# A change to a kernel

A Trainium2 kernel in raw Bass. Each change is traced through the code before it is run; then its result is given, and at the end why.

## The inputs

From the reference program:

~~~python
kernel_name = 'mk_adaln_attn_ffn_d4_seqx_r8_a2a9c1'
~~~

The reference program's inputs, by name, type and shape:

~~~text
x: float32 [4, 256, 256]
fside_BxSxS_0: float32 [4, 256, 256]
cond_512: float32 [4, 64]
L0_cond_w: float32 [256]
L0_cond_u: float32 [256]
L0_attn_w_qkv: float32 [256, 768]
L0_attn_b_qkv: float32 [768]
L0_attn_w_out: float32 [256, 256]
L0_attn_b_out: float32 [256]
L0_cond2_w: float32 [256]
L0_cond2_u: float32 [256]
L0_ffn_gate_w: float32 [16, 256]
L0_ffn_w13: float32 [16, 352, 256]
L0_ffn_w2: float32 [16, 256, 176]
L0_ffn_sw13: float32 [704, 256]
L0_ffn_sw2: float32 [256, 352]
L1_cond_w: float32 [256]
L1_cond_u: float32 [256]
L1_attn_key: float32 [2, 256, 256]
L1_attn_value: float32 [2, 256, 256]
L1_attn_Wqkv: float32 [768, 256]
L1_attn_Wproj: float32 [256, 256]
L1_attn_bproj: float32 [256]
L1_cond2_w: float32 [256]
L1_cond2_u: float32 [256]
L1_ffn_router_w: float32 [8, 256]
L1_ffn_gate_w: float32 [8, 176, 256]
L1_ffn_up_w: float32 [8, 176, 256]
L1_ffn_down_w: float32 [8, 256, 176]
L2_cond_w: float32 [256]
L2_cond_u: float32 [256]
L2_attn_A: float32 [256, 64]
L2_attn_B: float32 [256, 64]
L2_attn_C_w: float32 [256, 256]
L2_attn_C_b: float32 [256]
L2_attn_D_w: float32 [256, 256]
L2_attn_D_b: float32 [256]
L2_attn_log_delta: float32 [256]
L2_cond2_w: float32 [256]
L2_cond2_u: float32 [256]
L2_ffn_w_gate: float32 [1024, 256]
L2_ffn_w_up: float32 [1024, 256]
L2_ffn_w_down: float32 [256, 1024]
L2_ffn_ln_weight: float32 [1024]
L3_cond_w: float32 [256]
L3_cond_u: float32 [256]
L3_attn_Wq: float32 [256, 512]
L3_attn_Wk: float32 [256, 256]
L3_attn_Wv: float32 [256, 256]
L3_attn_Wo: float32 [512, 256]
L3_cond2_w: float32 [256]
L3_cond2_u: float32 [256]
L3_ffn_Wg: float32 [8, 256, 256]
L3_ffn_Wu: float32 [8, 256, 256]
L3_ffn_Wd: float32 [8, 256, 256]
L3_ffn_Ga: float32 [2, 256, 64]
L3_ffn_Gb: float32 [2, 64, 256]
L3_ffn_Ua: float32 [2, 256, 64]
L3_ffn_Ub: float32 [2, 64, 256]
L3_ffn_Da: float32 [2, 256, 64]
L3_ffn_Db: float32 [2, 64, 256]
L3_ffn_Wr: float32 [256, 8]
L3_ffn_temperature: float32 [1]
~~~

## The kernel

This version passes the check below. Parts that the changes do not touch are left out, as marked.

~~~python
from contextlib import ExitStack
import numpy as np
import concourse.bass as bass
from concourse import mybir
F32 = mybir.dt.float32
F32R = mybir.dt.float32r
BF16 = mybir.dt.bfloat16
ALU = mybir.AluOpType
ACT = mybir.ActivationFunctionType
AX = mybir.AxisListType
P = 128
B, T, C = 4, 256, 256
N = B * T
KC = C // P
HALF = N // 2
HEADS, SLOT = 16, 32
GROUPS = HEADS * SLOT // P
# ... lines 18 to 34 left out
def build(nc, io, out):
    ctx = ExitStack()
    with ctx:
# ... lines 38 to 41 left out
        banks = ctx.enter_context(nc.psum_tensor("bank", [P, 8, 512], F32))
        bank = [banks[:, i, :] for i in range(8)]
# ... lines 44 to 111 left out
        qk = c_rows[:, :, :].rearrange("p a (b t) -> p (a b) t", t=T)
# ... lines 113 to 158 left out
        def scan_dve(dve, back, ch, o):
# ... lines 160 to 167 left out
            if o:
                y = wkv_y[:, ch, :, :].rearrange("p a b -> p (a b)")
                src = y if back else keyed[:, ch, b, :, :].rearrange("p a b -> p (a b)")
# ... lines 171 to 195 left out
        def inv_act(act, o):
            den, n = wkv_y[:, :, 1, :], 2 * by_ln(o)
            act.wait_ge(wkv_den, o + 1)
            act.activation(den, den, ACT.Relu, bias=floor_c[:, 0:1]).then_inc(wkv_inv, 1)
            act.wait_ge(wkv_inv, inv_at(o) + 1)
            act.wait_ge(wkv_ev, o + 1)
            act.activation(wkv_e[:, :, :], den, ACT.Ln, bias=floor_c[:, 1:2]).then_inc(wkv_ln, 1)
            act.wait_ge(wkv_ln, n - 1)
            act.activation(wkv_e[:, :, :], wkv_e[:, :, :], ACT.Exp, scale=-1.0).then_inc(wkv_ln, 1)
# ... lines 205 to 227 left out
        def scale_act(act, ch, o):
            n, b = UNITS[o]
            act.wait_ge(wkv_fwd, 2 * o + ch + 1)
            y = wkv_y[:, ch, :, 0:T - 1]
            act.activation(y, y, ACT.Identity, scale=keep[:, ch, n * B + b:n * B + b + 1]).then_inc(wkv_scaled, 1)
# ... lines 233 to 240 left out
        def exp_act(act, o):
            n, b = UNITS[o]
            if by_ln(o):
                if o:
                    act.wait_ge(g_done, o)
            else:
                act.wait_ge(wkv_ev, o)
            if o:
                act.wait_ge(setup_a, (6, 7, 9, 10)[b])
                for ch in range(KC):
                    last = side_exp_act(act, wkv_e[:, ch, :], ch, n, b)
            else:
                for ch in range(KC):
                    last = act.activation(wkv_e[:, ch, :], side[:, ch, b * T:b * T + T], ACT.Exp, bias=wu[:, 1, ch, n:n + 1])
            last.then_inc(wkv_exp, 1)
        def sum_pool(pool, o):
            pool.wait_ge(wkv_ev, o + 1)
            pool.tensor_tensor(wkv_num[:, :, :], wkv_num[:, :, :], wkv_y[:, :, 0, :], ALU.add).then_inc(wkv_summed, 1)
# ... lines 259 to 310 left out
        def setup_pool(pool):
# ... lines 312 to 335 left out
            for g in range(GROUPS):
                pool.memset(sum_cols[:, g, g::GROUPS], 1.0).then_inc(const_p, 1)
                split = sum_rows[:, g, :].rearrange("p (j d) -> p j d", d=SLOT)
                pool.affine_select(out=split, in_=split, compare_op=ALU.not_equal, fill=1.0, base=-g,
                                   pattern=[[-SLOT, P // SLOT], [0, SLOT]], channel_multiplier=1).then_inc(const_p, 1)
                split = sum_pick[:, g, g::GROUPS].rearrange("p (j i) -> p j i", j=P // SLOT)
                pool.affine_select(out=split, in_=split, compare_op=ALU.not_equal, fill=1.0, base=-16,
                                   pattern=[[-SLOT, P // SLOT], [0, SLOT // GROUPS]], channel_multiplier=1).then_inc(const_p, 1)
# ... lines 344 to 413 left out
        def setup_dve(dve):
# ... lines 415 to 444 left out
            dve.memset(v_sb[:, :, 16::SLOT], 1.0).then_inc(slot_v, 1)
            dve.tensor_reduce(slot_one[:, :], ident[:, 16::SLOT], AX.X, ALU.add).then_inc(slot_v, 1)
# ... lines 447 to 488 left out
        n_copied = sem("n_copied")
# ... lines 490 to 492 left out
        n_v_ready = sem("n_v_ready")
        n_scores = sem("n_scores")
        n_maxed = sem("n_maxed")
        n_turned = sem("n_turned")
        n_added = sem("n_added")
        n_scores_t = sem("n_scores_t")
# ... lines 499 to 503 left out
        n_inv = sem("n_inv")
        n_spread = sem("n_spread")
        n_normed = sem("n_normed")
        n_out = sem("n_out")
# ... lines 508 to 514 stand in the diff
                self.x_ready, self.x_value = x_ready, x_value
                self.first, self.causal = first, causal
                self.W = 384 if causal else 512
                self.p_t = [prob_mem[:, 4 * self.W * i:4 * self.W * i + 4 * self.W].rearrange("p (j k) -> p j k", j=4) for i in range(2)]
                self.keys = ((0, 0, 0), (1, P if causal else 0, T))
                self.queries = ((0, 0, P if causal else T), (1, P if causal else T, T))
                self.maxes = act_s[:, 0, :].rearrange("p (i h c) -> p i h c", i=2, h=2)
                self.inv = act_s[:, 1, 0:T]
                self.tanh = work[:, 2:4, :] if causal else prob_mem[:, 0:2 * N].rearrange("p (k t) -> p k t", k=KC)
            def mixed(self, b):
                return attn_t if self.causal else work[:, b, :].rearrange("p (g t) -> p g t", t=T)
            def proj_pe(self, pe, b, n):
                f = self.first + b
                if n == 0:
# ... lines 529 to 548 stand in the diff
                                       w_attn[:, kc, 2 * GROUPS * P:ATTN_COLS], start=(kc == 0), stop=(kc == KC - 1))
# ... lines 550 to 598 stand in the diff
                if self.causal:
                    pe.wait_ge(n_masked, 4 * f + g + 1)
                else:
                    pe.wait_ge(n_exp, 4 * f + g + 1)
                if g == 0:
                    pe.wait_ge(n_v_ready, f + 1)
# ... lines 605 to 607 left out
                for k, q0, at in self.keys:
                    for j in range(4):
                        v0 = (4 * g + j) * SLOT
                        mm = pe.matmul(bank[6][SLOT * j:SLOT * j + SLOT, g % 2 * T + q0:g % 2 * T + T], v_sb[:, k, v0:v0 + SLOT],
                                       p[:, j, at:at + T - q0], start=(k == 0), stop=(k == 1), tile_position=(0, SLOT * j))
                mm.then_inc(n_mixed, 1)
# ... lines 614 to 620 stand in the diff
            def spread_bank(self, b, half):
                return bank[6] if half and b + 1 == B else bank[7]
            def spread_pe(self, pe, b, half):
                f = self.first + b
                pe.wait_ge(n_inv, f + 1)
                if half and b + 1 < B:
                    pe.wait_ge(n_added, 4 * f + 7)
# ... lines 628 to 632 left out
            def out_pe(self, pe, b):
                if b == 0:
                    pe.wait_ge(attn_w["L0_out"], 16)
                pe.wait_ge(n_normed, 2 * b + 2)
                for m in range(KC):
                    for ch in range(GROUPS):
                        mm = pe.matmul(self.out_at(b, m), w_out[:, ch, m * P:m * P + P], attn_t[:, ch, :],
                                       start=(ch == 0), stop=(ch == GROUPS - 1))
                mm.then_inc(n_out, 1)
            def tanh_act(self, act):
                if not self.causal:
                    for half in range(2):
                        act.wait_ge(self.x_ready, self.x_value + 2 * half)
                        tok = slice(half * HALF, half * HALF + HALF)
                        act.activation(self.tanh[:, :, tok], x[:, :, tok], ACT.Tanh, scale=0.5).then_inc(n_tanh, 1)
                    act.preload_act_table_set("natural_log_exp_and_others")
            def inputs(self, b):
                return hb if self.causal else G[:, G_SLOT[self.gate], :, b * T:b * T + T]
            def heads_act(self, act, b, n):
                if self.causal:
                    return
                f, pair = self.first + b, self.PAIRS[n]
                act.wait_ge(n_proj, 4 * f + n + 1)
                if n < 2 and b:
# ... lines 657 to 663 stand in the diff
                    a = act.activation(dst, src.rearrange("p (g t) -> p g t", g=2), ACT.Identity, bias=slot_one[:, 0:1])
                a.then_inc(n_copied, 1)
            def exp_act(self, act, b, g):
                i = 4 * (self.first + b) + g
                act.wait_ge(n_scores_t, i + 1)
                if i >= 2:
                    act.wait_ge(n_mixed, i - 1)
                act.activation(self.p_t[g % 2], banks[:, 2:6, 0:self.W], ACT.Exp).then_inc(n_exp, 1)
            def ctx_act(self, act, b, half):
                f = self.first + b
                act.wait_ge(n_mixed, 4 * f + 2 * half + 2)
                if half == 0 and b and self.causal:
                    act.wait_ge(n_out, f)
                act.activation(self.mixed(b)[:, 2 * half:2 * half + 2, :], bank[6].rearrange("p (g t) -> p g t", g=2), ACT.Copy)\
                   .then_inc(n_ctx, 1)
            def scale_act(self, act, b, i, ch):
                if i < len(self.units[b]):
                    scale_act(act, ch, self.units[b][i])
            def units_exp_act(self, act, b, i):
                if i < len(self.units[b]):
                    exp_act(act, self.units[b][i])
            def inv_act(self, act, b, i):
                if i < len(self.units[b]):
                    decay_act(act, self.units[b][i] + 1)
                    inv_act(act, self.units[b][i])
            def scan_dve(self, dve, b, i, back, ch):
                if i < len(self.units[b]):
                    scan_dve(dve, back, ch, self.units[b][i])
# ... lines 692 to 697 left out
            def gate_dve(self, dve, b):
                g = G[:, G_SLOT[self.gate], :, b * T:b * T + T]
                dve.wait_ge(n_tanh, self.first // 2 + b // 2 + 1)
                dve.wait_ge(g_done, UNITS.index((self.gate, b)) + 1)
                if self.causal and b:
                    dve.wait_ge(n_vproj, b)
                dve.scalar_tensor_tensor(out=hb[:, :, :] if self.causal else g, in0=self.tanh[:, :, b * T:b * T + T], scalar=1.0,
                                         in1=g, op0=ALU.add, op1=ALU.mult).then_inc(n_gated, 1)
            def values_dve(self, dve, b):
                f = self.first + b
                dve.wait_ge(n_vproj, f + 1)
                if f:
                    dve.wait_ge(n_mixed, 4 * f)
                dst = v_sb[:, :, :].rearrange("p t (h s) -> p t h s", s=SLOT)[:, :, :, 0:16]
                src = bank[7].rearrange("p (t h e) -> p t h e", t=2, e=16)
                if self.causal:
                    for tt in range(2):
                        v = dve.tensor_tensor(dst[:, tt], src[:, tt], bias_v[:, :].rearrange("p (h e) -> p h e", e=16), ALU.add)
                else:
                    for tt in range(2):
                        v = dve.tensor_copy(dst[:, tt], src[:, tt])
                v.then_inc(n_v_ready, 1)
            def rope_dve(self, dve, b, n):
                if not self.causal:
                    return
                pair = self.PAIRS[n]
# ... lines 724 to 730 stand in the diff
                                                 in1=turn_tab[:, pair // 2, :], op0=ALU.add, op1=ALU.mult)
                r.then_inc(n_copied, 1)
            def turn_weights_pool(self, pool):
                pool.wait_ge(attn_w["L0"], 16)
                w = [w_attn[:, kc, 0:2 * GROUPS * P].rearrange("p (h s) -> p h s", s=SLOT) for kc in range(KC)]
# ... lines 736 to 744 left out
            def tables_dve(self, dve):
# ... lines 746 to 750 left out
                rows = ([0] * 21 + [16] * 8 + [0] * 3, [0] * 17 + [21] * 4 + [0] * 4 + [21] * 4 + [0] * 3)
                sines = work[:, 1, 0:2 * T].rearrange("p (i t) -> p i t", i=2)
                dve.wait_ge(slot_v, 3)
                dve.stream_shuffle(turn_rows[:, 0:1], slot_one[:, :], rows[0]).then_inc(n_tab, 1)
                for i in range(2):
                    dve.stream_shuffle(turn_bias[:, i, :], bias_attn[:, i * GROUPS:i * GROUPS + GROUPS], bias[i]).then_inc(n_tab, 1)
# ... lines 757 to 759 left out
                dve.stream_shuffle(turn_rows[:, 1:2], turn_rows[:, 0:1], rows[1]).then_inc(n_tab, 1)
# ... lines 761 to 767 left out
            def max_dve(self, dve, b, p):
                f, g = self.first + b, p // 2
# ... lines 770 to 773 left out
                to = self.maxes[:, g % 2, :, SLOT * j + 16:SLOT * j + 64:SLOT]
                if self.causal:
                    for q, at, keys in self.queries:
                        r = dve.tensor_reduce(to[:, q, :], banks[:, 0:2, at:at + keys], AX.X, ALU.max, negate=True)
                else:
                    r = dve.tensor_reduce(to.rearrange("p h i -> p i h"), banks[:, 0:2, :].rearrange("p i (h k) -> p i h k", h=2),
                                          AX.X, ALU.max, negate=True)
                r.then_inc(n_maxed, 1)
            def add_dve(self, dve, b, g):
                dve.wait_ge(n_turned, 4 * (self.first + b) + g + 1)
                q = qk[:, g, :]
                dve.tensor_tensor(q, bank[7][:, 0:T], q, ALU.add).then_inc(n_added, 1)
            def inv_dve(self, dve, b):
                dve.wait_ge(n_sums, self.first + b + 1)
                dve.reciprocal(self.inv, bank[7][:, 0:T]).then_inc(n_inv, 1)
            def norm_dve(self, dve, b, half):
                dve.wait_ge(n_spread, 2 * (self.first + b) + half + 1)
                m = self.mixed(b)[:, 2 * half:2 * half + 2, :]
                dve.tensor_tensor(m, self.spread_bank(b, half).rearrange("p (g t) -> p g t", g=2), m, ALU.mult).then_inc(n_normed, 1)
            def tail_dve(self, dve, b):
                dve.wait_ge(n_out, self.first + b + 1)
# ... lines 795 to 799 left out
            def mask_pool(self, pool, b, g):
                if not self.causal:
                    return
                pool.wait_ge(n_exp, 4 * b + g + 1)
                for at in (0, 2 * P):
                    p = self.p_t[g % 2][:, :, at:at + P]
                    m = pool.affine_select(out=p, in_=p, compare_op=ALU.is_ge, fill=0.0, base=0,
                                           pattern=[[0, 4], [1, P]], channel_multiplier=-1)
                m.then_inc(n_masked, 1)
            def pool(self, pool):
                if not self.causal:
                    pool.wait_ge(self.x_ready, self.x_value)
# ... lines 812 to 828 stand in the diff
        class CausalAttention(SoftmaxAttention):
            def pe(self, pe):
                pe.wait_ge(attn_w[self.name], 16)
                pe.wait_ge(const_p, CONSTS)
                pe.wait_ge(w_turned, 12)
                pe.wait_ge(n_zeroed, 1)
# ... lines 835 to 876 stand in the diff
                self.sums_pe(pe, B - 1)
                F0.gate_pe(pe, 0, 0)
                self.spread_pe(pe, B - 1, 0)
                F0.up_pe(pe, 0, 0)
                self.spread_pe(pe, B - 1, 1)
                F0.logits_pe(pe, 0)
                self.out_pe(pe, B - 1)
            def act(self, act):
# ... lines 885 to 917 stand in the diff
            def dve(self, dve):
                dve.wait_ge(misc_in, 16 * 3)
                dve.wait_ge(n_zeroed, 1)
                self.gate_dve(dve, 0)
                keys_dve(dve)
                self.tables_dve(dve)
                dve.wait_ge(n_tab, 11)
                self.rope_dve(dve, 0, 0)
# ... lines 926 to 969 stand in the diff
                self.inv_dve(dve, B - 1)
                self.norm_dve(dve, B - 1, 0)
                self.norm_dve(dve, B - 1, 1)
                F0.mul_dve(dve, 0, 0)
                F0.lo_dve(dve, 0, 0)
                self.tail_dve(dve, B - 1)
        class OpenAttention(SoftmaxAttention):
            def pe(self, pe):
                pe.wait_ge(attn_w[self.name], 32)
                pe.wait_ge(n_zeroed, 2)
# ... lines 980 to 1019 stand in the diff
                self.mix_pe(pe, B - 1, 3)
                self.sums_pe(pe, B - 1)
                self.out_pe(pe, 1, range(B - 1))
# ... lines 1023 to 1030 left out
            def out_pe(self, pe, tb, sources):
                if sources[0] == 0 and tb == 0:
                    pe.wait_ge(n_maxed, 8 * (self.first + B))
                if sources[-1] == B - 1:
                    pe.wait_ge(n_normed, 2 * (self.first + B) - 1 + tb // 2)
                else:
                    pe.wait_ge(n_normed, 2 * (self.first + B) - 2)
# ... lines 1038 to 1042 left out
                    mm.then_inc(n_out, 1)
            def act(self, act):
                self.tanh_act(act)
                self.heads_act(act, 0, 0)
# ... lines 1047 to 1080 stand in the diff
                gate_exps_act(act, 6, range(B))
                F1.tanh_act(act, 0)
            def dve(self, dve):
                dve.wait_ge(n_zeroed, 2)
                for b in range(B):
                    self.max_dve(dve, b, 0)
                    self.scan_dve(dve, b, 0, False, 0)
                    if b == 0:
# ... lines 1089 to 1118 stand in the diff
                    self.scan_dve(dve, b, 1, True, 1)
                    self.den_dve(dve, b, 1)
                    self.made_dve(dve, b, 1)
                self.inv_dve(dve, B - 1)
                self.norm_dve(dve, B - 1, 0)
                self.norm_dve(dve, B - 1, 1)
# ... lines 1125 to 1149 left out
        class CappedAttention:
            PAIRS = (0, 2, 1, 3)
            WIDE = 384
            def __init__(self, gate, made, x_ready, x_value):
                self.gate, self.made = gate, made
                self.x_ready, self.x_value = x_ready, x_value
                self.qk = (qk, h.rearrange("p k (a t) -> p (k a) t", t=T))
# ... lines 1157 to 1160 left out
            def values_pe(self, pe, b):
# ... lines 1162 to 1166 left out
                for tt in range(2):
                    for kc in range(KC):
                        mm = pe.matmul(bank[4][:, tt * C:tt * C + C], hb[:, kc, tt * P:tt * P + P],
                                       w_attn[:, kc, 2 * GROUPS * P:ATTN_COLS], start=(kc == 0), stop=(kc == KC - 1))
                mm.then_inc(c_vproj, 1)
            def heads_pe(self, pe, b, n):
                to = bank[4] if n == 2 else bank[5]
# ... lines 1174 to 1183 left out
                for g in range(2):
                    for kc in range(KC):
                        mm = pe.matmul(to[:, g * T:g * T + T], w_attn[:, kc, (self.at(n).start + g) * P:(self.at(n).start + g + 1) * P],
# ... lines 1187 to 1190 left out
            def scores_pe(self, pe, b, g):
                if g in (0, 2):
                    pe.wait_ge(c_rope, 12 * b + (8 if g == 0 else 12))
                if 4 * b + g:
                    pe.wait_ge(c_cap, 4 * b + g)
                m = self.qk[b % 2]
                for k, q0, at in self.KEYS:
                    for j in range(4):
                        rows = slice(SLOT * j, SLOT * j + SLOT)
                        mm = pe.matmul(bank[j][:, at:at + T - q0], m[rows, GROUPS + g // 2, k * P:k * P + P], m[rows, g, q0:T],
                                       start=True, stop=True, tile_position=(SLOT * j, 0))
                mm.then_inc(c_scores, 1)
            def mix_pe(self, pe, b, g):
# ... lines 1204 to 1212 left out
                for k, q0, at in self.KEYS:
                    for j in range(4):
                        rows, v0 = slice(SLOT * j, SLOT * j + SLOT), b % 2 * C + (4 * (g // 2) + j) * SLOT
                        pe.matmul(bank[6][rows, q0:T], v_sb[:, k, v0:v0 + SLOT], p[:, j, at:at + T - q0],
                                  start=(k == 0), stop=(k == 1), tile_position=(0, SLOT * j))
                for k, q0, at in self.KEYS:
                    for j in range(4):
                        rows = slice(SLOT * j, SLOT * j + SLOT)
# ... lines 1221 to 1278 left out
            def heads_act(self, act, b, n):
                act.wait_ge(c_proj, 3 * b + n + 1)
                if n == 0 and b >= 2:
                    act.wait_ge(c_scores, 4 * (b - 1))
                src = bank[4] if n == 2 else bank[5]
                act.activation(self.qk[b % 2][:, self.at(n), :], src.rearrange("p (g t) -> p g t", g=2), ACT.Copy)\
                   .then_inc(c_copied, 1)
            def exp_act(self, act, b, g):
                i = 4 * b + g
                p = self.p_t[i % 2]
                act.wait_ge(c_scores, i + 1)
                if i >= 2:
                    act.wait_ge(c_mixed, i - 1)
                act.activation(p, banks[:, 0:4, 0:self.WIDE], ACT.Tanh, scale=1.0 / (16.0 * CAP)).then_inc(c_cap, 1)
                act.wait_ge(c_cap, i + 1)
                act.activation(p, p, ACT.Exp, scale=CAP).then_inc(c_exp, 1)
            def ctx_act(self, act, b, g):
                act.wait_ge(c_mixed, 4 * b + g + 1)
                if g == 0 and b >= 2:
                    act.wait_ge(c_out, b - 1)
                act.activation(self.mixed[b % 2][:, g, :], bank[6][:, 0:T], ACT.Copy).then_inc(c_ctx, 1)
# ... lines 1300 to 1338 left out
            def values_dve(self, dve, b):
                dve.wait_ge(c_vproj, b + 1)
                if b >= 2:
                    dve.wait_ge(c_mixed, 4 * (b - 1))
                dve.tensor_copy(v_sb[:, :, b % 2 * C:b % 2 * C + C], bank[4].rearrange("p (t c) -> p t c", t=2)).then_inc(c_v_ready, 1)
            def rope_dve(self, dve, b, n):
                at = 12 * b + 4 * n
                dst = self.qk[b % 2][:, self.at(n), :]
# ... lines 1347 to 1353 left out
                dve.tensor_tensor(rope_b[:, :, :], dst, cos, ALU.mult).then_inc(c_rope, 1)
                dve.stream_shuffle(rope_a[:, :, :], dst, ROPE32).then_inc(c_rope, 1)
# ... lines 1356 to 1358 left out
                dve.tensor_tensor(dst, rope_a[:, :, :], rope_b[:, :, :], ALU.add).then_inc(c_rope, 1)
            def norm_dve(self, dve, b):
                dve.wait_ge(c_mixed, 4 * b + 4)
                dve.reciprocal(self.SUM_INV, bank[7][:, 0:T]).then_inc(c_inv, 1)
                dve.wait_ge(c_ctx, 4 * b + 4)
                for half in range(2):
                    dve.wait_ge(c_spread, 2 * b + half + 1)
                    m = self.mixed[b % 2][:, 2 * half:2 * half + 2, :]
                    dve.tensor_tensor(m, bank[4 + half].rearrange("p (g t) -> p g t", g=2), m, ALU.mult).then_inc(c_normed, 1)
# ... lines 1368 to 1444 left out
        class Experts:
            PERIOD = 10
            def __init__(self, name, gate, order, plain, experts, rows, units, unit_from, x_ready, x_value, route_at, sources, before, k):
# ... lines 1448 to 1453 left out
                self.tanh, self.gated, self.hi, self.lo, self.logits, self.c_turned, self.c_copied, self.c_out, self.x_done = ffn_sems
# ... lines 1455 to 1464 left out
                first = c_rows[:, 0, :].rearrange("p (k t) -> p k t", k=KC) if name == "L3" else h[:, :, 0:HALF]
# ... lines 1466 to 1495 left out
            def sp(self, sp):
# ... lines 1497 to 1501 left out
                if self.name == "L0":
                    sp.wait_ge(n_copied, 4 * B)
# ... lines 1504 to 1575 left out
            def turn_pe(self, pe):
                L, E = self, self.E
                if L.plain:
                    pe.wait_ge(L.act_lo, L.count(1, 0))
                pe.wait_ge(L.r_step, L.route_steps)
                for half in range(2):
                    for tt in range(4):
                        mm = pe.transpose(bank[L.turn_banks[half]][0:E, tt * P:tt * P + P],
                                          route[:, 0, (half * 4 + tt) * E:(half * 4 + tt + 1) * E], ident[:, :])
                    mm.then_inc(L.c_turned, 1)
# ... lines 1586 to 1760 left out
            def sum_pool(self, pool, p, half):
                unit, i, _ = self.at(p, half)
                if unit is not None and i == 8:
                    sum_pool(pool, unit)
# ... lines 1765 to 1844 left out
            def dve(self, dve):
# ... lines 1846 to 1885 left out
                for half in range(2):
                    dve.wait_ge(L.down, L.count(L.chunks - 1, half))
                    for m in range(KC):
                        xs = x[:, m, half * HALF:half * HALF + HALF]
                        dve.tensor_tensor(xs, bank[4 + 2 * m + half][:, :], xs, ALU.add).then_inc(L.x_done, 1)
# ... lines 1891 to 1902 left out
            def largest_dve(self, dve, src):
                for t in range(TILES):
                    dve.max(self.top[:, t, :], src[:, t, :]).then_inc(self.r_step, 1)
# ... lines 1906 to 2036 left out
        def mixer_act(act):
            act.wait_ge(rest_in, 16 * 4)
            for half in range(2):
                tok = slice(half * HALF, half * HALF + HALF)
                act.wait_ge(F1.x_done, 6 + 2 * half)
# ... lines 2042 to 2120 left out
        def bit_pe(pe):
            def turn(pair):
                pe.wait_ge(bit_gated, pair // 2 + 1)
# ... lines 2124 to 2264 left out
        def bit_dve(dve):
            def scales(half):
                at, base = slice(4 * half, 4 * half + 4), BIT_STEPS[half]
                for pair in (2 * half, 2 * half + 1):
                    dve.wait_ge(bit_turned, pair + 1)
# ... lines 2270 to 2361 left out
        F0 = Experts("L0", 1, list(range(22, 25)) + list(range(22)), 3, 16, 176, list(range(8, 16)), 3, n_x_done, B, 0,
# ... lines 2363 to 2372 left out
        def _(sp):
# ... lines 2374 to 2397 left out
            for g in range(GROUPS):
                for j in range(4):
                    to, at = SLOT * j, SLOT * (2 * (j % 2) + g % 2)
# ... lines 2401 to 2405 left out
            sp.wait_ge(F3.x_done, 10)
            sp.dma_start(out[:, :, 0:HALF], x[:, :, 0:HALF]).then_inc(out_done, 16)
            for m in range(KC):
                sp.wait_ge(F3.x_done, 11 + m)
# ... lines 2410 to 2462 left out
def expert_chunks(gate, up, down):
    rows = gate.shape[0]
# ... lines 2465 to 2477 left out
    for first, dims in ((0, 4), (2, 32)):
# ... lines 2479 to 2547 left out
~~~

## The check

Each version is built for the chip and then run in the instruction-level simulator with its race detector on. The run must end, and the outputs must be finite and agree with the reference within bounds. A version can fail by a data race, a semaphore race, a deadlock, NaN or inf, wrong values, a read of memory that it has not written, or a refusal by the build. The simulator fills memory that was never written with NaN and refuses most reads of bytes that still belong to an earlier tile.

## Change 1, to the kernel above

~~~diff
--- before.py
+++ after.py
@@ -508,7 +508,7 @@
         n_x_done = sem("n_x_done")
         class SoftmaxAttention:
             PAIRS = (0, 2, 1, 3)
-            TURN = (2, 3, 0, 1)
+            PROJ = (0, 1, 7, 0)
             BIAS = {"L0": 2 * GROUPS, "L1": 2 * GROUPS + KC}
             def __init__(self, name, gate, units, x_ready, x_value, first, causal):
                 self.name, self.gate, self.units = name, gate, units
@@ -529,20 +529,18 @@
                     pe.wait_ge(n_gated, f + 1)
                     if b:
                         pe.wait_ge(n_maxed, 8 * f)
-                if n == 2 and b:
-                    pe.wait_ge(n_added, 4 * f)
-                if n == 2 and b == 0 and not self.causal:
-                    pe.wait_ge(F0.x_done, 4)
+                if n == 2:
+                    pe.wait_ge(n_added, 4 * f + 1)
                 if n == 3:
-                    pe.wait_ge(n_copied, 4 * f + 3)
-                pair, to = self.PAIRS[n], (bank[0], bank[1], bank[7], bank[7])[n]
+                    pe.wait_ge(n_maxed, 8 * f + 4)
+                pair, to = self.PAIRS[n], bank[self.PROJ[n]]
                 for g in range(2):
                     for kc in range(KC):
                         mm = pe.matmul(to[:, g * T:g * T + T], w_attn[:, kc, (pair * 2 + g) * P:(pair * 2 + g + 1) * P],
                                        self.inputs(b)[:, kc, :], start=(kc == 0), stop=(kc == KC - 1))
                 mm.then_inc(n_proj, 1)
             def values_pe(self, pe, b):
-                pe.wait_ge(n_added, 4 * (self.first + b) + 1)
+                pe.wait_ge(n_added, 4 * (self.first + b) + 2)
                 for tt in range(2):
                     for kc in range(KC):
                         mm = pe.matmul(bank[7][:, tt * C:tt * C + C], self.inputs(b)[:, kc, tt * P:tt * P + P],
@@ -550,49 +548,70 @@
                 mm.then_inc(n_vproj, 1)
             def heads(self, p):
                 return ((i, (2 * p + i) // 4, slice(SLOT * ((2 * p + i) % 4), SLOT * ((2 * p + i) % 4) + SLOT)) for i in range(2))
+            def behind(self, b, p):
+                return (b, p // 2 - 2) if p >= 4 else (b - 1, p // 2 + 2)
             def scores_pe(self, pe, b, p):
                 f = self.first + b
                 if p in (0, 4):
                     pe.wait_ge(n_copied, 4 * f + p // 2 + 2)
                 if p:
                     pe.wait_ge(n_maxed, 8 * f + p)
+                bt, g = self.behind(b, p)
+                if bt >= 0 and p % 2 == 0:
+                    self.scores_t_wait(pe, bt, g)
                 if self.causal:
                     for i in range(2):
                         pe.matmul(bank[i][:, 0:384], ident_bf[:, :], negmask[:, :], start=True, stop=False)
-                for q, at, keys in self.queries:
-                    for i, g, rows in self.heads(p):
-                        mm = pe.matmul(bank[i][:, at:at + keys], qk[rows, g, q * P:q * P + P], qk[rows, GROUPS + g, 0:keys],
+                for part in range(2):
+                    q, at, keys = self.queries[part]
+                    for i, gs, rows in self.heads(p):
+                        mm = pe.matmul(bank[i][:, at:at + keys], qk[rows, gs, q * P:q * P + P], qk[rows, GROUPS + gs, 0:keys],
                                        start=not self.causal, stop=q == 1 or not self.causal, tile_position=(rows.start, 0))
+                    if bt >= 0:
+                        mt = self.scores_t_part(pe, g, part, (0, 1) if p % 2 else (2, 3))
                 mm.then_inc(n_scores, 1)
+                if bt >= 0 and p % 2:
+                    mt.then_inc(n_scores_t, 1)
             def turn_pe(self, pe, b, g):
                 f = self.first + b
                 pe.wait_ge(n_maxed, 8 * f + 2 * g + 2)
-                if g == 0:
-                    pe.wait_ge(n_copied, 4 * f + 4)
+                if g == 0 and b:
+                    pe.wait_ge(n_added, 4 * f)
+                if g == 0 and b == 0 and not self.causal:
+                    pe.wait_ge(F0.x_done, 4)
                 if g == 1:
-                    pe.wait_ge(n_v_ready, f + 1)
-                if g == 2 and b:
-                    pe.wait_ge(n_normed, 2 * f - 1)
+                    pe.wait_ge(n_copied, 4 * f + 3)
+                if g == 2:
+                    if b:
+                        pe.wait_ge(n_normed, 2 * f - 1)
+                    else:
+                        pe.wait_ge(n_v_ready, f + 1)
                 if g == 3 and b:
                     if self.causal:
                         pe.wait_ge(n_x_done, f)
                     else:
                         pe.wait_ge(n_normed, 2 * f)
-                if g >= 2 and b == 0:
-                    pe.wait_ge(n_added, 4 * f + g)
+                if g == 3 and b == 0:
+                    pe.wait_ge(n_added, 4 * f + 3)
                 for q in range(2):
                     mm = pe.transpose(bank[7][:, q * P:q * P + P], self.maxes[:, g % 2, q, :], ident[:, :])
                 mm.then_inc(n_turned, 1)
-            def scores_t_pe(self, pe, b, g):
+            def scores_t_wait(self, pe, b, g):
                 i = 4 * (self.first + b) + g
                 pe.wait_ge(n_added, i + 1)
                 if i:
                     pe.wait_ge(n_exp, i)
-                for k, q0, at in self.keys:
-                    for j in range(4):
-                        rows = slice(SLOT * j, SLOT * j + SLOT)
-                        mm = pe.matmul(bank[2 + j][:, at:at + T - q0], qk[rows, GROUPS + g, k * P:k * P + P],
-                                       qk[rows, g, q0:T], start=True, stop=True, tile_position=(SLOT * j, 0))
+            def scores_t_part(self, pe, g, part, heads):
+                k, q0, at = self.keys[part]
+                for j in heads:
+                    rows = slice(SLOT * j, SLOT * j + SLOT)
+                    mm = pe.matmul(bank[2 + j][:, at:at + T - q0], qk[rows, GROUPS + g, k * P:k * P + P],
+                                   qk[rows, g, q0:T], start=True, stop=True, tile_position=(SLOT * j, 0))
+                return mm
+            def scores_t_pe(self, pe, b, g):
+                self.scores_t_wait(pe, b, g)
+                for part in range(2):
+                    mm = self.scores_t_part(pe, g, part, range(4))
                 mm.then_inc(n_scores_t, 1)
             def mix_pe(self, pe, b, g):
                 f = self.first + b
@@ -614,7 +633,10 @@
             def sums_pe(self, pe, b):
                 f = self.first + b
                 pe.wait_ge(n_ctx, 2 * f + 2)
-                pe.wait_ge(n_added, 4 * f + 6 if b + 1 < B else 4 * f + 4)
+                if b + 1 < B:
+                    pe.wait_ge(n_v_ready, f + 2)
+                else:
+                    pe.wait_ge(n_added, 4 * f + 4)
                 for g in range(GROUPS):
                     mm = pe.matmul(bank[7][:, 0:T], sum_pick[:, g, :], self.mixed(b)[:, g, :], start=(g == 0), stop=(g == GROUPS - 1))
                 mm.then_inc(n_sums, 1)
@@ -657,7 +679,7 @@
                     act.wait_ge(n_scores_t, 4 * f - 2)
                 if n >= 2 and b:
                     act.wait_ge(n_scores_t, 4 * f)
-                src, dst = (bank[0], bank[1], bank[7], bank[7])[n], qk[:, pair * 2:pair * 2 + 2, :]
+                src, dst = bank[self.PROJ[n]], qk[:, pair * 2:pair * 2 + 2, :]
                 if pair < 2:
                     a = act.activation(dst, src.rearrange("p (g t) -> p g t", g=2), ACT.Copy, scale=0.25)
                 else:
@@ -724,7 +746,7 @@
                 dve.wait_ge(n_proj, 4 * b + n + 1)
                 if b:
                     dve.wait_ge(n_scores_t, 4 * b - 2 if n < 2 else 4 * b)
-                src = (bank[0], bank[1], bank[7], bank[7])[n]
+                src = bank[self.PROJ[n]]
                 for g in range(2):
                     r = dve.scalar_tensor_tensor(out=qk[:, 2 * pair + g, :], in0=src[:, g * T:g * T + T],
                                                  scalar=turn_bias[:, pair // 2, 2 * pair % 4 + g:2 * pair % 4 + g + 1],
@@ -812,17 +834,18 @@
                     pool.memset(act_s[:, 0, :], 0.0).then_inc(n_zeroed, 1)
                 for b in range(B):
                     if b:
+                        self.mask_pool(pool, b - 1, 1)
+                        self.mask_pool(pool, b - 1, 2)
                         self.mask_pool(pool, b - 1, 3)
+                    self.sum_pool(pool, b, 0)
                     self.mask_pool(pool, b, 0)
-                    self.sum_pool(pool, b, 0)
-                    self.mask_pool(pool, b, 1)
-                    self.mask_pool(pool, b, 2)
                     self.sum_pool(pool, b, 1)
                     if not self.causal and b == B - 2:
                         for p in (0, 1):
                             F1.gu_pool(pool, p)
                             F1.d_pool(pool, p)
-                self.mask_pool(pool, B - 1, 3)
+                for g in range(1, 4):
+                    self.mask_pool(pool, B - 1, g)
             def sum_pool(self, pool, b, i):
                 if i < len(self.units[b]):
                     sum_pool(pool, self.units[b][i])
@@ -835,42 +858,42 @@
                 self.proj_pe(pe, 0, 0)
                 self.proj_pe(pe, 0, 1)
                 for b in range(B):
-                    if b:
-                        self.scores_t_pe(pe, b - 1, 3)
+                    self.scores_pe(pe, b, 0)
+                    if b:
+                        self.mix_pe(pe, b - 1, 1)
+                    self.scores_pe(pe, b, 1)
+                    self.turn_pe(pe, b, 0)
+                    self.scores_pe(pe, b, 2)
+                    if b:
                         self.mix_pe(pe, b - 1, 2)
-                    self.scores_pe(pe, b, 0)
                     self.proj_pe(pe, b, 2)
-                    self.scores_pe(pe, b, 1)
+                    self.scores_pe(pe, b, 3)
                     self.proj_pe(pe, b, 3)
-                    self.scores_pe(pe, b, 2)
                     if b:
                         self.mix_pe(pe, b - 1, 3)
-                    self.turn_pe(pe, b, 0)
-                    self.scores_pe(pe, b, 3)
+                    self.turn_pe(pe, b, 1)
+                    self.scores_pe(pe, b, 4)
                     self.values_pe(pe, b)
-                    self.scores_pe(pe, b, 4)
-                    self.turn_pe(pe, b, 1)
-                    self.scores_t_pe(pe, b, 0)
+                    self.scores_pe(pe, b, 5)
                     if b:
                         self.sums_pe(pe, b - 1)
-                    self.scores_pe(pe, b, 5)
+                    self.scores_pe(pe, b, 6)
                     if b:
                         self.spread_pe(pe, b - 1, 0)
-                    self.scores_pe(pe, b, 6)
-                    self.scores_t_pe(pe, b, 1)
+                    self.mix_pe(pe, b, 0)
                     self.turn_pe(pe, b, 2)
-                    self.mix_pe(pe, b, 0)
+                    self.scores_pe(pe, b, 7)
                     if b:
                         self.spread_pe(pe, b - 1, 1)
-                    self.scores_pe(pe, b, 7)
-                    self.scores_t_pe(pe, b, 2)
                     if b:
                         self.out_pe(pe, b - 1)
-                    self.mix_pe(pe, b, 1)
                     self.turn_pe(pe, b, 3)
                     if b + 1 < B:
                         self.proj_pe(pe, b + 1, 0)
+                    if b + 1 < B:
                         self.proj_pe(pe, b + 1, 1)
+                self.scores_t_pe(pe, B - 1, 2)
+                self.mix_pe(pe, B - 1, 1)
                 self.scores_t_pe(pe, B - 1, 3)
                 self.mix_pe(pe, B - 1, 2)
                 self.mix_pe(pe, B - 1, 3)
@@ -885,33 +908,39 @@
                 act.wait_ge(misc_in, 16 * 3)
                 self.tanh_act(act)
                 for b in range(B):
+                    if b:
+                        self.exp_act(act, b - 1, 1)
                     self.units_exp_act(act, b, 0)
-                    if b:
-                        self.exp_act(act, b - 1, 3)
-                    self.scale_act(act, b, 0, 0)
-                    self.scale_act(act, b, 0, 1)
-                    if b:
-                        self.ctx_act(act, b - 1, 1)
-                    self.exp_act(act, b, 0)
+                    self.scale_act(act, b, 0,0)
+                    self.scale_act(act, b, 0,1)
+                    if b:
+                        self.ctx_act(act, b - 1, 0)
+                    if b:
+                        self.exp_act(act, b - 1, 2)
                     if b == B - 1:
                         gate_exps_act(act, 2, (0, 1))
+                    if b:
+                        self.exp_act(act, b - 1, 3)
                     if b == 0:
                         act.wait_ge(n_gated, self.first + 1)
+                    if b:
+                        self.ctx_act(act, b - 1, 1)
                     self.inv_act(act, b, 0)
-                    self.exp_act(act, b, 1)
                     if b == B - 1:
                         gate_exps_act(act, 2, (2, 3))
-                    self.exp_act(act, b, 2)
+                    self.exp_act(act, b, 0)
+                    self.scale_act(act, b, 1,0)
                     if b == B - 1:
                         act.wait_ge(n_gated, B)
                         gate_exps_act(act, 3, (0, 1))
-                    self.scale_act(act, b, 1, 0)
-                    self.scale_act(act, b, 1, 1)
-                    self.ctx_act(act, b, 0)
+                    self.scale_act(act, b, 1,1)
+                    self.units_exp_act(act, b, 1)
                     if b == B - 1:
                         gate_exps_act(act, 3, (2, 3))
-                    self.units_exp_act(act, b, 1)
                     self.inv_act(act, b, 1)
+                self.exp_act(act, B - 1, 1)
+                self.exp_act(act, B - 1, 2)
+                self.ctx_act(act, B - 1, 0)
                 self.exp_act(act, B - 1, 3)
                 F0.tanh_act(act, 0)
                 self.ctx_act(act, B - 1, 1)
@@ -926,44 +955,45 @@
                 self.rope_dve(dve, 0, 1)
                 for b in range(B):
                     self.max_dve(dve, b, 0)
-                    self.rope_dve(dve, b, 2)
                     self.scan_dve(dve, b, 0, False, 0)
                     self.max_dve(dve, b, 1)
                     self.scan_dve(dve, b, 0, False, 1)
-                    self.rope_dve(dve, b, 3)
+                    self.add_dve(dve, b, 0)
                     self.max_dve(dve, b, 2)
-                    self.add_dve(dve, b, 0)
                     self.scan_dve(dve, b, 0, True, 0)
                     self.max_dve(dve, b, 3)
+                    self.rope_dve(dve, b, 2)
+                    self.rope_dve(dve, b, 3)
+                    self.add_dve(dve, b, 1)
                     self.scan_dve(dve, b, 0, True, 1)
+                    self.max_dve(dve, b, 4)
                     self.values_dve(dve, b)
-                    self.max_dve(dve, b, 4)
-                    self.add_dve(dve, b, 1)
                     self.den_dve(dve, b, 0)
+                    self.max_dve(dve, b, 5)
                     if b:
                         self.inv_dve(dve, b - 1)
-                    self.max_dve(dve, b, 5)
-                    if b:
-                        self.norm_dve(dve, b - 1, 0)
                     self.made_dve(dve, b, 0)
                     self.max_dve(dve, b, 6)
+                    if b:
+                        self.norm_dve(dve, b - 1, 0)
+                    self.scan_dve(dve, b, 1, False, 0)
                     self.add_dve(dve, b, 2)
-                    self.scan_dve(dve, b, 1, False, 0)
+                    self.max_dve(dve, b, 7)
                     if b:
                         self.norm_dve(dve, b - 1, 1)
                     self.scan_dve(dve, b, 1, False, 1)
-                    self.max_dve(dve, b, 7)
                     if b + 1 < B:
                         self.gate_dve(dve, b + 1)
                     if b:
                         self.tail_dve(dve, b - 1)
+                    self.add_dve(dve, b, 3)
+                    if b + 1 < B:
+                        self.rope_dve(dve, b + 1, 0)
+                    if b + 1 < B:
+                        self.rope_dve(dve, b + 1, 1)
                     self.scan_dve(dve, b, 1, True, 0)
-                    self.add_dve(dve, b, 3)
                     self.scan_dve(dve, b, 1, True, 1)
                     self.den_dve(dve, b, 1)
-                    if b + 1 < B:
-                        self.rope_dve(dve, b + 1, 0)
-                        self.rope_dve(dve, b + 1, 1)
                     self.made_dve(dve, b, 1)
                 F0.gate_h_dve(dve, 0)
                 F0.low_h_dve(dve, 0)
@@ -980,40 +1010,40 @@
                 self.proj_pe(pe, 0, 0)
                 self.proj_pe(pe, 0, 1)
                 for b in range(B):
-                    if b:
-                        self.scores_t_pe(pe, b - 1, 3)
+                    self.scores_pe(pe, b, 0)
+                    if b:
+                        self.mix_pe(pe, b - 1, 1)
+                    self.scores_pe(pe, b, 1)
+                    self.turn_pe(pe, b, 0)
+                    self.scores_pe(pe, b, 2)
+                    if b:
                         self.mix_pe(pe, b - 1, 2)
                     self.proj_pe(pe, b, 2)
-                    self.scores_pe(pe, b, 0)
+                    self.scores_pe(pe, b, 3)
                     self.proj_pe(pe, b, 3)
-                    self.scores_pe(pe, b, 1)
-                    self.scores_pe(pe, b, 2)
                     if b:
                         self.mix_pe(pe, b - 1, 3)
-                    self.turn_pe(pe, b, 0)
-                    self.scores_pe(pe, b, 3)
+                    self.turn_pe(pe, b, 1)
+                    self.scores_pe(pe, b, 4)
                     self.values_pe(pe, b)
-                    self.scores_pe(pe, b, 4)
-                    self.turn_pe(pe, b, 1)
-                    self.scores_t_pe(pe, b, 0)
+                    self.scores_pe(pe, b, 5)
                     if b:
                         self.sums_pe(pe, b - 1)
-                    self.scores_pe(pe, b, 5)
-                    self.scores_t_pe(pe, b, 1)
                     self.scores_pe(pe, b, 6)
                     if b:
                         self.spread_pe(pe, b - 1, 0)
                     self.mix_pe(pe, b, 0)
                     self.turn_pe(pe, b, 2)
+                    self.scores_pe(pe, b, 7)
                     if b:
                         self.spread_pe(pe, b - 1, 1)
-                    self.scores_pe(pe, b, 7)
-                    self.scores_t_pe(pe, b, 2)
                     self.turn_pe(pe, b, 3)
-                    self.mix_pe(pe, b, 1)
                     if b + 1 < B:
                         self.proj_pe(pe, b + 1, 0)
+                    if b + 1 < B:
                         self.proj_pe(pe, b + 1, 1)
+                self.scores_t_pe(pe, B - 1, 2)
+                self.mix_pe(pe, B - 1, 1)
                 self.scores_t_pe(pe, B - 1, 3)
                 self.out_pe(pe, 0, range(B - 1))
                 self.mix_pe(pe, B - 1, 2)
@@ -1047,34 +1077,40 @@
                 self.heads_act(act, 0, 1)
                 for b in range(B):
                     if b:
+                        self.exp_act(act, b - 1, 1)
+                    self.scale_act(act, b, 0,0)
+                    self.scale_act(act, b, 0,1)
+                    if b:
+                        self.ctx_act(act, b - 1, 0)
+                    if b:
+                        self.exp_act(act, b - 1, 2)
+                    self.units_exp_act(act, b, 0)
+                    self.heads_act(act, b, 2)
+                    self.heads_act(act, b, 3)
+                    if b:
                         self.exp_act(act, b - 1, 3)
-                    self.heads_act(act, b, 2)
-                    self.scale_act(act, b, 0, 0)
-                    self.heads_act(act, b, 3)
-                    self.scale_act(act, b, 0, 1)
-                    self.units_exp_act(act, b, 0)
-                    if b:
-                        self.ctx_act(act, b - 1, 1)
                     if b == 0:
                         act.wait_ge(n_gated, self.first + B)
+                    if b:
+                        self.ctx_act(act, b - 1, 1)
+                    self.inv_act(act, b, 0)
                     self.exp_act(act, b, 0)
-                    self.inv_act(act, b, 0)
-                    self.exp_act(act, b, 1)
-                    self.exp_act(act, b, 2)
-                    self.scale_act(act, b, 1, 0)
-                    self.ctx_act(act, b, 0)
-                    self.scale_act(act, b, 1, 1)
+                    self.scale_act(act, b, 1,0)
+                    self.scale_act(act, b, 1,1)
                     self.units_exp_act(act, b, 1)
                     if b + 1 < B:
                         self.heads_act(act, b + 1, 0)
+                    if b + 1 < B:
                         self.heads_act(act, b + 1, 1)
-                    if b + 1 == B:
-                        self.exp_act(act, b, 3)
                     self.inv_act(act, b, 1)
                     if b == B - 2:
                         for p in (0, 1):
                             F1.split_gu_act(act, p)
                             F1.split_d_act(act, p)
+                self.exp_act(act, B - 1, 1)
+                self.exp_act(act, B - 1, 2)
+                self.ctx_act(act, B - 1, 0)
+                self.exp_act(act, B - 1, 3)
                 self.ctx_act(act, B - 1, 1)
                 act.wait_ge(n_proj, 4 * (self.first + B))
                 act.wait_ge(n_vproj, self.first + B)
@@ -1089,30 +1125,30 @@
                         self.gate_dve(dve, 1)
                     self.max_dve(dve, b, 1)
                     self.scan_dve(dve, b, 0, False, 1)
+                    self.add_dve(dve, b, 0)
                     self.max_dve(dve, b, 2)
                     self.scan_dve(dve, b, 0, True, 0)
-                    self.add_dve(dve, b, 0)
                     self.max_dve(dve, b, 3)
                     self.scan_dve(dve, b, 0, True, 1)
                     if b == 0:
                         self.gate_dve(dve, 2)
                         self.gate_dve(dve, 3)
-                    self.values_dve(dve, b)
                     self.add_dve(dve, b, 1)
                     self.max_dve(dve, b, 4)
+                    self.values_dve(dve, b)
                     self.den_dve(dve, b, 0)
+                    self.max_dve(dve, b, 5)
                     if b:
                         self.inv_dve(dve, b - 1)
-                    self.max_dve(dve, b, 5)
                     self.made_dve(dve, b, 0)
+                    self.max_dve(dve, b, 6)
                     if b:
                         self.norm_dve(dve, b - 1, 0)
-                    self.max_dve(dve, b, 6)
+                    self.scan_dve(dve, b, 1, False, 0)
                     self.add_dve(dve, b, 2)
-                    self.scan_dve(dve, b, 1, False, 0)
+                    self.max_dve(dve, b, 7)
                     if b:
                         self.norm_dve(dve, b - 1, 1)
-                    self.max_dve(dve, b, 7)
                     self.scan_dve(dve, b, 1, False, 1)
                     self.add_dve(dve, b, 3)
                     self.scan_dve(dve, b, 1, True, 0)
~~~

### Trace

1. Hunks, in order.
 - TURN is dropped and PROJ=(0,1,7,0) added, so projection n=3 moves from bank 7 to bank 0.
 - proj_pe and values_pe get new n_added and n_maxed waits.
 - scores_pe gains `behind` and interleaves half of a transposed-score group (banks 2-5). turn_pe gets new bank 7 waits.
 - sums_pe waits n_v_ready f+2 instead of n_added 4f+6.
 - heads_act and rope_dve read `bank[self.PROJ[n]]`.
 - Pool masks 1 to 3 move to the next trip.
 - The PE, ACT and DVE orders of both attention classes are rewritten, with tails after the loop.

2. Coverage of `behind`. p=4,5 give (b,0); p=6,7 give (b,1); p=0,1 give (b-1,2); p=2,3 give (b-1,3). At b=0, p<4 gives bt=-1, so nothing is emitted. The tails emit (B-1,2) and (B-1,3). Even p does heads 2,3 and odd p heads 0,1, both parts. n_scores_t rises only at odd p, on `mt`, the last matmul issued. Since the Trainium skill states that matmuls complete in program order, that increment covers both halves. Every group is counted once and in order.

3. Row tiles. Can two row tiles meet in one bank? At even p, scores use rows 0-63 into banks 0,1, and the transposed part uses rows 64-127 into banks 4,5. At odd p, rows 64-127 go to banks 0,1 and rows 0-63 to banks 2,3. Bank sets are disjoint, and each bank sees one row tile within a call. In the causal case the negmask matmul with `start=True` opens banks 0,1, and no interleaved `start=True` touches those banks, so accumulation survives.

4. Banks 2-5 against the exponential. At even p, scores_t_wait waits n_exp i, meaning all earlier groups were read; exp_act waits n_scores_t i+1. Odd p needs no further wait because no exp can start between the halves. In L1, i=16 first: n_added 17 follows turn 0, which waits `F0.x_done, 4`. F0's use of banks 4-7 is closed by that.

5. Bank 7, trip b>0, in PE order.
 - turn 0 waits n_added 4f (the previous add 3).
 - proj 2 waits n_added 4f+1. turn 1 waits n_copied 4f+3, the copy of proj 2.
 - values waits n_added 4f+2. sums(b-1) has f'=f-1 and waits n_v_ready f'+2=f+1, the evacuation of those values.
 - spread 0 waits n_inv; turn 2 waits n_normed 2f-1; spread 1 waits n_added 4f'+7=4f+3; turn 3 waits n_x_done f or n_normed 2f.
 For b=0, turn 2 waits n_v_ready and turn 3 waits n_added 4f+3. Each writer waits for the last reader. The placement of `out_at` is left out; turn 3's n_x_done wait for the causal class is the old one.

6. Banks 0 and 1. proj 3 waits n_maxed 8f+4, so the reduce of p=3 is over. scores p=4 waits n_copied 4f+4 as well as n_maxed 8f+4, so the proj 3 copy is over. proj 0 of the next trip waits n_maxed 8(f+1). scores p=0 waits n_copied 4f+2. No overlap.

7. qk bytes. Does a new head copy destroy groups 2,3 that scores_t(b-1,2..3) still reads in trip b? PAIRS sends n=2 to qk[2:4] and n=3 to qk[6:8], and the copies wait n_scores_t 4b (4f in heads_act), reached at p=3. n=0,1 write qk[0:2] and qk[4:6], waiting the count after group 1, reached at p=7 of the old trip. add_dve changes qk[g] only after turn g, which waits n_maxed 8f+2g+2, so plain scores of group g are done. Both directions hold.

8. maxes. Part of max_dve is left out, but DVE's own order helps: add 0 stands before max 4, add 1 before max 6, add 2 before the next max 0, and add 3 before the next max 2. Each add waits n_turned for the transpose that read that half, so the reuse is ordered by printed lines.

9. Probabilities and values. exp i waits n_mixed i-1. exp(b-1,3) needs mix(b-1,1), which PE issues between scores 0 and 1. v_sb is rewritten after n_mixed 4f; mix(b-1,3) stands before values(b). hb is rewritten after n_vproj, and values_pe is the last reader on PE. attn_t: ctx half 0 waits n_out f. Two lines of mix_pe's bank 6 wait are left out; ctx order still follows mix order.

10. Deadlock, causal middle trip. scores 0 needs exp(b-1,1), the first ACT entry, fed by scores 7 of the old trip. mix(b-1,1) needs pool mask 1, first on Pool. scores 2 needs exp(b-1,2), behind scale on ACT; scale needs the forward scans, behind max 0 and max 1, both already fed. proj 2 needs add 0, which precedes max 2. proj 3 needs max 3. rope 2 and rope 3 come after max 3 and wait proj and n_scores_t 4b, fed by scores 3. mix(b-1,3) needs exp(b-1,3), fed. turn 1 needs rope 2; scores 4 needs rope 3 and exp(b-1,3). All advance.

11. Second half. scores 6 needs exp(b,0), which sits behind inv_act on ACT; that needs den_dve, which follows max 4 and values on DVE, both fed before scores 5. den's Pool sum stands behind masks 1 to 3, already released. sums needs ctx(b-1,1), fed by mix(b-1,3). mix(b,0) needs mask 0, behind sum(b,0), fed by the scans. turn 2 needs norm 0, placed before add 2 on DVE. spread 1 needs add 2, and norm 1 comes after. out, then tail, then turn 3 and add 3: tail precedes add 3, matching n_x_done. No cycle.

12. ACT issues scale(b,1,·) before units_exp(b,1). Could the scan need that exp? The old causal order also put scale before it, and the old open order put scale(b,0) before its exp, so that dependency cannot exist in a version that finished.

13. Open class. heads 2 and heads 3 precede exp(b-1,3); proj 3 needs only max 3, and scores 3 needs exp(b-1,2), which is earlier on ACT. heads 0,1 of the next trip need n_maxed 8f, before inv(b,1). At b=0, n_gated first+B is reached before add 1. No cycle there.

14. Tails. scores_t 2 needs exp 1; mix 1; exp 2 needs both; ctx 0 needs mix 1; scores_t 3 needs exp 2; exp 3 needs mix 1; then mix 2 and mix 3. Pool's masks 1..3 match. This drains.

15. Remaining. Omitted waits in gate_exps_act and F1.split are not visible; the moved calls still stand after the same finished units. TURN has no use in the printed lines. No buffer grows.

16. Forecast: a pass. The riskiest new access is proj 3 in bank 0 between reduces, closed by `pe.wait_ge(n_maxed, 8 * f + 4)` and by scores p=4's n_copied wait. What remains open is in left-out lines.

Verdict before the run: it passes the check (chance of passing: 82 in 100).

### Result

The version passed the check.

## Why change 1 passed

A near version deadlocked:

~~~text
DeadlockException: Deadlock detected!
simulate(): machine quiescent with 53 timeline(s) still parked — deadlock:
  core 0 I-2423: parked on SemWait { wait: SyncWait { sync_type: semaphore, id: 148, ant_name: Some("n_turned"), wait_mode: sem_ge_imm, wait_value: Some(6), wait_reg: None }, receive_overhead_ns: 7 }
  core 0 I-506: parked on SemWait { wait: SyncWait { sync_type: semaphore, id: 107, ant_name: Some("wkv_bwd"), wait_mode: sem_ge_imm, wait_value: Some(8), wait_reg: None }, receive_overhead_ns: 8 }
[cut]
~~~

From that version to this one:

~~~diff
--- before.py
+++ after.py
@@ -920,5 +920,4 @@
                     if b == B - 1:
                         gate_exps_act(act, 2, (0, 1))
-                    self.inv_act(act, b, 0)
                     if b:
                         self.exp_act(act, b - 1, 3)
@@ -927,4 +926,5 @@
                     if b:
                         self.ctx_act(act, b - 1, 1)
+                    self.inv_act(act, b, 0)
                     if b == B - 1:
                         gate_exps_act(act, 2, (2, 3))
~~~

It could most easily have broken in the causal ACT order, at `self.inv_act(act, b, 0)` against `self.exp_act(act, b - 1, 3)`. `inv_act` waits `wkv_den`, which by its name `den_dve(b, 0)` raises; the body of `den_dve` is left out. On DVE that call stands after `self.add_dve(dve, b, 1)`, which waits for `turn_pe(b, 1)`. On PE that turn stands after `self.mix_pe(pe, b - 1, 3)`, whose `n_masked` wait needs the mask after `exp_act(b - 1, 3)`. So this exponential must come before `inv_act` on ACT, and in this version it does.

The near version put `inv_act` first. At b=1 the circle closes: ACT waits inside `inv_act` for DVE, DVE stands at add 1, PE at mix(0,3), and that mix needs the exponential queued behind ACT's wait. The message shows `n_turned` with value 6, which is 4·1+1+1: `add_dve` for first=0, b=1, g=1. The `wkv_bwd` wait of 8 is ACT's own, at the `decay_act` that `inv_act` calls first; its line is not printed.

The rule comes from the code: each engine's queue holds at its first unmet wait. Moving `ctx_act(b - 1, 1)` ahead as well came with the same edit; whether it alone matters is not run.

On a chip. No chip run of this version is shown, and a pass in the simulator leaves that open.

The trace in hindsight. Steps 10 and 11 decided it: "mix(b-1,3) needs exp(b-1,3), fed" and `inv_act` needing `den_dve` after max 4. Neither says that the exponential must stand before `inv_act`; step 16 names bank 0 as the riskiest place, while the near run shows this ACT order to be fragile too.

Step 1, "Pool masks 1 to 3 move to the next trip": only masks 1 and 2 move, since `mask_pool(pool, b - 1, 3)` was already there. Step 3, "each bank sees one row tile within a call": in the causal class the `ident_bf` matmul also writes banks 0 and 1 using all 128 rows. Step 14, "exp 2 needs both": `act.wait_ge(n_mixed, i - 1)` makes exp 2 wait for mix 0, not mix 1; only exp 3 waits for mix 1, and the tail still drains.

Steps 5, 8, 9 and 15 rested partly on left-out lines (`out_at`, `max_dve`, bank 6 wait, gate and F1 calls); the pass settles these for the simulator only.

To carry over. When work of the previous trip is shifted into the next one on several queues, check each blocking wait on ACT against the older exponentials behind it: follow the wait through DVE and PE and see whether it needs one of them.
